# A change to a kernel

A Trainium2 kernel in raw Bass. Each change is traced through the code before it is run; then its result is given, and at the end why.

## The inputs

The reference program's inputs, by name, type and shape:

~~~text
x: float32 [6250, 256]
src: int32 [100000]
dst: int32 [100000]
edge_weight: float32 [100000]
L0_gnn_W_weight: float32 [256, 256]
L0_gnn_W_bias: float32 [256]
L0_ffn_W_ih: float32 [1024, 256]
L0_ffn_W_hh: float32 [1024, 256]
L0_ffn_b_ih: float32 [1024]
L0_ffn_b_hh: float32 [1024]
L0_ffn_W_lin: float32 [2, 256]
L0_ffn_b_lin: float32 [2]
L0_ffn_fw_att: float32 [1, 256]
L0_ffn_bw_att: float32 [1, 256]
~~~

## The kernel

This version passes the check below. Parts that the changes do not touch are left out, as marked.

~~~python
from contextlib import ExitStack
import concourse.bass as bass
from concourse import mybir
N, D, E = 6250, 256, 100000
P = 128
G4 = 4 * D
H = D // 2
EP, EC = 125, 800
NB = -(-N // P)
LASTB = N - (NB - 1) * P
TILES = (E + NB * (P - 1)) // P + 1
TU = 10
TILES = -(-TILES // TU) * TU
GB = TU // 2
SEGS, SEGL = 125, 50
WARM = 70
SU = 16
BU = 7
SHORT = (32, 64)
CH = 176
NCH = (EC - sum(SHORT)) // CH
XPR = WARM + N + WARM + SEGL
TOL = 2.0 ** -19
OU = 10
EPS = 1e-5
CLOSED = -1.0e4
def build(nc, A, out, slow_sweeps=SEGS - 1, tol=TOL):
    f32, i32, u8 = mybir.dt.float32, mybir.dt.int32, mybir.dt.uint8
    u32 = mybir.dt.uint32
    bf16 = mybir.dt.bfloat16
    ALU = mybir.AluOpType
    ACT = mybir.ActivationFunctionType
    AX = mybir.AxisListType
    ds = bass.ds
    RMAX = bass.bass_isa.ReduceOp.max
    sup_d = nc.dram_tensor("support_scratch", [NB * P, D], f32).ap()
    rec_d = nc.dram_tensor("record_scratch", [P * TILES, 3], f32).ap()
    xp_d = nc.dram_tensor("gate_input_scratch", [XPR, G4], f32).ap()
    x1_d = nc.dram_tensor("x1_scratch", [NB * P, D], f32).ap()
    with ExitStack() as ctx:
        def sb(name, shape, dt=f32):
            return ctx.enter_context(nc.sbuf_tensor(name, shape, dt))
        def pb(name, shape, dt=f32):
            return ctx.enter_context(nc.psum_tensor(name, shape, dt))
        def sem(name):
            return ctx.enter_context(nc.semaphore(name))
        big_a = sb("big_a", [P, NB + 1, D])
        big_b = sb("big_b", [P, NB + 1, D])
        big_c = sb("big_c", [P, NB + 1, D])
        consts = sb("consts_sb", [P, 5, P])
        ident, iota, before, shift, ones = (consts[:, i, :] for i in range(5))
# ... lines 52 to 72 left out
        ends_col = sb("ends_col", [NB, 1])
# ... lines 74 to 78 left out
        sums = sb("sums", [P, NB])
        var = sb("var", [P, NB])
        rstd = sb("rstd", [P, NB])
        tmp = sb("tmp", [P, NB])
# ... lines 83 to 90 left out
        taken = {"rank": 0, "later": 0}
        def part(stage, shape, dt=f32):
            size = 1
            for n in shape[1:]:
                size *= n
            at = taken[stage]
            taken[stage] += size
            view = spare[stage][0:shape[0], at:at + size]
            if dt != f32:
                view = view.bitcast(dt)
            if len(shape) == 3:
                view = view.rearrange("p (a b) -> p a b", a=shape[1])
            return view
        src_sb = part("rank", [EP, EC], i32)
        dst_sb = part("rank", [EP, EC], i32)
        bk_i = part("rank", [EP, EC], i32)
        pos_i = part("rank", [EP, EC], i32)
        w_sb = part("rank", [EP, EC])
        bk = part("rank", [EP, EC // 2]).bitcast(bf16)
        mask = part("rank", [EP, BU * EC // 2]).bitcast(bf16).rearrange("p (b c) -> p b c", b=BU)
        bk_c = part("rank", [EP, CH])
        pos_c = part("rank", [EP, CH])
        mask_c = part("rank", [EP, BU * CH // 4]).bitcast(u8).rearrange("p (b c) -> p b c", b=BU)
        cum = part("rank", [EP, BU, CH])
        pos_t = part("rank", [EP, CH], i32)
        row_t = part("rank", [EP, CH], i32)
        row_f = part("rank", [EP, CH])
        tile_iota = part("rank", [NB, TILES])
        tile_ge = part("rank", [NB, TILES])
        table_f = part("rank", [1, TILES])
        b_hh = part("later", [P, G4])
        rows = part("later", [P, TU, D])
        oneh = part("later", [P, TU, P])
        w_hh = part("later", [P, 2, G4])
# ... lines 125 to 128 left out
        h_t = part("later", [P, 2, SEGS])
# ... lines 130 to 134 left out
        run, diff, base, t_h, t_s, t_o, t_w = (late[0:SEGS, i * D:(i + 1) * D] for i in range(7))
# ... lines 136 to 138 left out
        stats = sb("stats", [P, NB, 6])
        mean = sb("mean", [P, NB])
        bank = [pb(f"bank{i}", [P, 512]) for i in range(8)]
# ... lines 142 to 149 left out
        counted = sem("edges_counted")
# ... lines 151 to 160 left out
        dgo = sem("vector_may_loop")
# ... lines 162 to 168 left out
        added = sem("tile_added")
        var_r = sem("variance_ready")
        sq = sem("sqrt_done")
# ... lines 172 to 175 left out
        pj = sem("projected")
        pr_r = sem("projection_copied")
        st0 = [sem(f"projection_stored{i}") for i in range(2)]
        xn_r2 = sem("normalised2_ready")
        xt_p2 = sem("transposed2_in_psum")
        xt_r2 = sem("transposed2_ready")
        pj2 = sem("projected2")
        pr_r2 = sem("projection2_copied")
        st2 = [sem(f"projection2_stored{i}") for i in range(2)]
        x1_r = sem("x1_ready")
        x1_st = sem("x1_stored")
        x1_ld = sem("x1_by_segment_loaded")
        pad_r = sem("pad_rows_ready")
        pad_s = sem("pad_rows_stored")
        xp_l = [sem(f"gate_input_loaded{i}") for i in range(2)]
        inj = sem("gate_input_in_psum")
        g_r = [sem(f"gates_ready{x}") for x in range(2)]
        a_if = [sem(f"act_i_f_done{x}") for x in range(2)]
        a_g = [sem(f"tanh_g_done{x}") for x in range(2)]
# ... lines 195 to 198 left out
        h_r = [sem(f"h_ready{x}") for x in range(2)]
        t_p = [sem(f"h_transposed_in_psum{x}") for x in range(2)]
        t_r = [sem(f"h_transposed_ready{x}") for x in range(2)]
# ... lines 202 to 218 left out
        STEPS = WARM + SEGL
        TSLOW = STEPS + slow_sweeps * SEGL
        @block.sync
        def _(sp):
            sp.dma_start(src_sb, A["src"].rearrange("(p c) -> p c", p=EP)).then_inc(load_s, 16)
            sp.dma_start(consts[:], A["consts"].rearrange("k p f -> p k f")).then_inc(load_c, 16)
            sp.dma_start(tile_iota, A["tile_iota"].partition_broadcast(NB)).then_inc(load_c, 16)
            sp.dma_start(dst_sb, A["dst"].rearrange("(p c) -> p c", p=EP)).then_inc(load_e, 16)
            sp.dma_start(w_sb, A["edge_weight"].rearrange("(p c) -> p c", p=EP)).then_inc(load_e, 16)
            sp.wait_ge(zeroed, 2)
            sp.dma_start(rec_d.rearrange("(p t) k -> p (t k)", p=P),
                         rec2.rearrange("p t k -> p (t k)")).then_inc(rec_zero, 16)
            sp.dma_start(big_a[:, 0:NB - 1, :], A["x"][0:(NB - 1) * P, :].rearrange("(b p) f -> p b f", p=P)
                         ).then_inc(load_x, 16)
            sp.dma_start(big_a[0:LASTB, NB - 1, :], A["x"][(NB - 1) * P:N, :]).then_inc(load_x, 16)
            for k, (name, tile) in enumerate([("w_gnn", w_gnn), ("w_ih", w_ih), ("w_hh", w_hh)]):
                sp.dma_start(tile[:, :, :], A[name].rearrange("(k p) f -> p k f", p=P)).then_inc(load_w, 16)
# ... lines 236 to 241 left out
            sp.dma_start(bw[:], A["bw"].partition_broadcast(P)).then_inc(load_w, 16)
            def store_support(t, q, nth):
                first = sp.snap(t * P) if not isinstance(t, int) else t * P
                sp.wait_ge(pr_r, t + 1)
                sp.dma_start(sup_d[ds(first, P), :], pr[:, q, 0:D]).then_inc(st0[q], 16)
            with sp.Fori(0, NB // 2) as it:
                store_support(it * 2, 0, it)
                store_support(it * 2 + 1, 1, it)
            store_support(NB - 1, 0, NB // 2)
            for q in range(2):
                sp.wait_ge(scat[q], 16 * EC // 2)
            sp.dma_start(rec2.rearrange("p t k -> p (t k)"),
                         rec_d.rearrange("(p t) k -> p (t k)", p=P)).then_inc(rec_l, 16)
            sp.wait_ge(pad_r, 1)
            sp.dma_start(xp_d[0:WARM, :], pr[0:WARM, 0, :]).then_inc(pad_s, 16)
            sp.wait_ge(x1_r, 1)
            sp.dma_start(x1_d.rearrange("(b p) f -> p b f", p=P), big_b[:, 0:NB, :]).then_inc(x1_st, 16)
            def store_gate_input(t, q):
                first = sp.snap(t * P + WARM) if not isinstance(t, int) else t * P + WARM
                sp.wait_ge(pr_r2, t + 1)
                sp.dma_start(xp_d[ds(first, P), :], pr[:, q, :]).then_inc(st2[q], 16)
            sp.wait_ge(pad_s, 16)
            with sp.Fori(0, NB // 2) as it:
                store_gate_input(it * 2, 0)
                store_gate_input(it * 2 + 1, 1)
# ... lines 267 to 270 left out
            sp.dma_start(x1s, x1_d[0:N, :].rearrange("(k l) f -> k l f", l=SEGL)).then_inc(x1_ld, 16)
            def load_gate_input(u, t, q, first=False):
                row = t if isinstance(t, int) else sp.snap(t)
                if not first:
                    sp.wait_ge(inj, u - 1)
                sp.dma_start(xp[:, q, :], xp_d[ds(row, SEGS, step=SEGL), :]).then_inc(xp_l[q], 16)
            load_gate_input(0, 0, 0, True)
            load_gate_input(1, 1, 1, True)
# ... lines 279 to 294 left out
        def _(pool):
            nc.gpsimd.memset(big_a[:, NB - 1, :], 0.0).then_inc(zeroed, 1)
            nc.gpsimd.memset(rec2, 0.0).then_inc(zeroed, 1)
            pool.wait_ge(rec_zero, 16)
            HU = SU // 2
# ... lines 300 to 307 left out
            GU = TU // 2
            for q in range(2):
                pool.wait_ge(st0[q], 16 * (NB // 2 + 1 - q))
            def gather(it):
                for q in range(2):
                    pool.wait_ge(gst, it * 2 + (q + 1))
                    pool.sem_inc(go, 1)
                    for j in range(GU):
                        s = q * GU + j
                        pool.indirect_dma_start(
                            out=rows[:, s, :], out_offset=None, in_=sup_d,
                            in_offset=bass.IndirectOffsetOnAxis(ap=stg_g[:, q, j:j + 1], axis=0)
                        ).then_inc(gat[s], 16)
            with pool.Fori(0, TILES // TU) as it:
                gather(it)
            G = nc.gpsimd
            def output(j, n):
                pool.wait_ge(terms_r, n + 1)
                if not isinstance(n, int) or n > 0:
                    pool.wait_ge(o_v, n)
                G.tensor_tensor(t_s, run, diff, ALU.mult)
                G.tensor_tensor(t_o, t_h, t_w, ALU.subtract).then_inc(terms_u, 1)
                pool.wait_ge(terms_u, n + 1)
                G.tensor_tensor(own[:, ds(j, 1), :].rearrange("k l f -> k (l f)"), t_o, t_s, ALU.add).then_inc(o_v, 1)
            pool.wait_ge(begun, 1)
            output(0, 0)
# ... lines 334 to 346 left out
        @block.scalar
        def _(act):
            HU = SU // 2
            GU = TU // 2
            def stage_scatter(it, q, first=False):
                if not first:
                    act.wait_ge(scat[q], it * (16 * HU))
                nc.scalar.copy(stg_i[:, q, :], posf[:, ds(it * SU + q * HU, HU)])
                nc.scalar.copy(stg_r[:, q, :, :], recs[:, ds(it * SU + q * HU, HU), :]).then_inc(staged, 1)
            def sqrt_var(nth):
                act.wait_ge(var_r, nth)
                nc.scalar.activation(tmp[:], var[:], ACT.Sqrt).then_inc(sq, 1)
            def copy_transposed(t, q, ready, used, out_ready, first=False):
                act.wait_ge(ready, t + 1)
                if not first:
                    act.wait_ge(used, t - 1)
                nc.scalar.copy(xt[:, q, :, :], bank[q][:, 0:2 * P].rearrange("p (k n) -> p k n", k=2)
                               ).then_inc(out_ready, 1)
            def stage_chunks(first, chunks, width):
                with act.Fori(0, chunks) as c:
                    act.wait_ge(placed, c + (done[0] + 1))
                    act.sem_inc(ago, 1)
                    with act.Fori(0, width // SU) as i:
                        stage_scatter(c * (width // SU) + i + first, 0)
                        stage_scatter(c * (width // SU) + i + first, 1)
                done[0] += chunks
            act.wait_ge(placed, 1)
            stage_scatter(0, 0, True)
            stage_scatter(0, 1, True)
            with act.Fori(1, SHORT[0] // SU) as it:
                stage_scatter(it, 0)
                stage_scatter(it, 1)
            done = [1]
            for k in range(1, len(SHORT)):
                stage_chunks(sum(SHORT[:k]) // SU, 1, SHORT[k])
            stage_chunks(sum(SHORT) // SU, 2, CH)
            sqrt_var(1)
            stage_chunks(sum(SHORT) // SU + 2 * (CH // SU), NCH - 2, CH)
            def stage_gather(it, q, first=False):
                if not first:
                    act.wait_ge(prod, it * TU + (q * GU + GU - TU))
                src = rec2[:, ds(it * TU + q * GU, GU), :]
                nc.scalar.copy(stg_g[:, q, :], src[:, :, 0])
                nc.scalar.copy(stg_w[:, q, :, :], src[:, :, 1:3]).then_inc(gst, 1)
            act.wait_ge(rec_l, 16)
            stage_gather(0, 0, True)
            stage_gather(0, 1, True)
            with act.Fori(1, TILES // TU) as it:
                stage_gather(it, 0)
                stage_gather(it, 1)
            sqrt_var(2)
            copy_transposed(0, 0, xt_p2, pj2, xt_r2, True)
            copy_transposed(1, 1, xt_p2, pj2, xt_r2, True)
            with act.Fori(1, NB // 2) as it:
                copy_transposed(it * 2, 0, xt_p2, pj2, xt_r2)
                copy_transposed(it * 2 + 1, 1, xt_p2, pj2, xt_r2)
            copy_transposed(NB - 1, 0, xt_p2, pj2, xt_r2)
            act.preload_act_table_set("sigmoid_and_others")
            def step(u, q):
                def candidate(x):
                    act.wait_ge(g_r[x], u + 1)
                    nc.scalar.activation(act_if[:, x, :], bank[2 * q + x][0:SEGS, H:3 * H], ACT.Sigmoid
                                         ).then_inc(a_if[x], 1)
                    nc.scalar.activation(gc[:, x, q, 0, :], bank[2 * q + x][0:SEGS, 0:H], ACT.Tanh
                                         ).then_inc(a_g[x], 1)
                def output_gate(x):
                    nc.scalar.activation(act_o[:, x, :], bank[2 * q + x][0:SEGS, 3 * H:4 * H], ACT.Sigmoid
                                         ).then_inc(a_o[x], 1)
                def tanh_c(x):
                    act.wait_ge(c_r[x], u + 1)
                    nc.scalar.activation(act_c[:, x, :], gc[:, x, 1 - q, 1, :], ACT.Tanh).then_inc(a_c[x], 1)
                candidate(0)
                output_gate(0)
                candidate(1)
                tanh_c(0)
                output_gate(1)
                tanh_c(1)
            with act.Fori(0, STEPS // 2) as it:
                step(it * 2, 0)
                step(it * 2 + 1, 1)
            act.wait_ge(flg, 1)
            ok = act.value_load(flag[0:1, 0:1], min_val=0, max_val=1)
            with act.If(ok == 0):
# ... lines 430 to 434 left out
        def _(dve):
            count = [0]
            def link(ins):
                count[0] += 1
                ins.then_inc(v, 1)
                dve.wait_ge(v, count[0])
            V = nc.vector
            dve.wait_ge(load_s, 16)
# ... lines 443 to 445 left out
            with dve.Fori(0, NB // BU) as g:
                n = g * 3 + count[0]
                V.tensor_scalar(num[:], iota[0:EP, ds(g * BU, BU)], 0.0, None, ALU.add).then_inc(v, 1)
                dve.wait_ge(v, n + 1)
                for b in range(BU):
                    ins = V.tensor_scalar(mask[:, b, :], bk, num[:, b:b + 1], 0.0, ALU.is_equal, ALU.add,
                                          accum_out=cnt_g[:, b:b + 1])
                ins.then_inc(v, 1)
                dve.wait_ge(v, n + 2)
                V.tensor_scalar(cnt[:, ds(g * BU, BU)], cnt_g[:], 0.0, None, ALU.add).then_inc(v, 1)
                dve.wait_ge(v, n + 3)
            count[0] += 3 * (NB // BU)
            V.memset(pos_c, 0.0).then_inc(counted, 1)
            dve.wait_ge(load_e, 32)
            link(V.tensor_scalar(pos_i, src_sb, P - 1, None, ALU.bitwise_and))
            dve.wait_ge(rec_zero, 16)
            V.tensor_copy(recs[:, :, 2], pos_i)
            V.tensor_copy(recs[:, :, 1], w_sb)
            link(V.tensor_copy(recs[:, :, 0], dst_sb))
            dve.wait_ge(prefixed, 1)
            link(V.tensor_copy(tot[:], bank[0][:, 0:NB]))
            link(V.tensor_scalar(tot_i[:], tot[:], float(P - 1), None, ALU.add))
# ... lines 468 to 471 left out
            link(V.tensor_scalar(tmp[:], tmp[:], float(P), -1.0, ALU.mult, ALU.add))
            V.tensor_tensor(pos0[:], tmp[0:EP, :], bank[1][0:EP, 0:NB], ALU.add).then_inc(ends_r, 1)
            dve.wait_ge(ends_r, 1)
            def rank(first, chunks, width):
                def wide(a):
                    return a.rearrange("p (o c) -> p o c", o=1).broadcast_to([EP, BU, width])
                def deep(a):
                    return a.rearrange("p (b o) -> p b o", o=1).broadcast_to([EP, BU, width])
                bkc, posc, post, rowt, rowf = (a[:, 0:width] for a in (bk_c, pos_c, pos_t, row_t, row_f))
                maskc, cumc = mask_c[:, :, 0:width], cum[:, :, 0:width]
                per_g = 3 + BU
                each = (NB // BU) * per_g + 6
                done = ranked[0]
                with dve.Fori(0, chunks) as c:
                    m = c * each + count[0]
                    V.tensor_scalar(bkc, bk[:, ds(c * width + first, width)], 0.0, None, ALU.add).then_inc(v, 1)
                    dve.wait_ge(v, m + 1)
                    dve.sem_inc(dgo, 1)
                    with dve.Fori(0, NB // BU) as g:
                        n = c * each + g * per_g + (count[0] + 1)
                        V.tensor_tensor(maskc, wide(bkc), deep(iota[0:EP, ds(g * BU, BU)]), ALU.is_equal
                                        ).then_inc(v, 1)
                        dve.wait_ge(v, n + 1)
                        for b in range(BU):
                            ins = V.tensor_tensor_scan(cumc[:, b, :], maskc[:, b, :], maskc[:, b, :],
                                                       pos0[:, ds(g * BU + b, 1)], ALU.add, ALU.bypass)
                        ins.then_inc(v, 1)
                        dve.wait_ge(v, n + 2)
                        V.tensor_scalar(pos0[:, ds(g * BU, BU)], cumc[:, :, width - 1], 0.0, None, ALU.add
                                        ).then_inc(v, 1)
                        for b in range(BU):
                            V.copy_predicated(posc, maskc[:, b, :], cumc[:, b, :]).then_inc(v, 1)
                            dve.wait_ge(v, n + (b + 4))
                            dve.sem_inc(dgo, 1)
                    n = c * each + (count[0] + each - 5)
                    V.tensor_copy(post, posc).then_inc(v, 1)
                    dve.wait_ge(v, n + 1)
                    V.tensor_scalar(rowt, post, 7, None, ALU.arith_shift_right).then_inc(v, 1)
                    dve.wait_ge(v, n + 2)
                    V.tensor_copy(rowf, rowt).then_inc(v, 1)
                    V.tensor_scalar(post, post, P - 1, None, ALU.bitwise_and).then_inc(v, 1)
                    dve.wait_ge(v, n + 4)
                    V.scalar_tensor_tensor(posf[:, ds(c * width + first, width)], post, float(TILES), rowf,
                                           ALU.mult, ALU.add).then_inc(placed, 1)
                    dve.wait_ge(placed, c + (done + 1))
                    dve.sem_inc(v, 1)
                count[0] += each * chunks
                ranked[0] += chunks
# ... lines 520 to 522 left out
            rank(sum(SHORT), 2, CH)
            dve.wait_ge(ends_t, 1)
            link(V.tensor_copy(ends_col[:], bank[2][0:NB, 0:1]))
            V.tensor_scalar(tile_ge, tile_iota, ends_col[:, 0:1], None, ALU.is_ge).then_inc(ge_done, 1)
            dve.wait_ge(table_s, 1)
            V.tensor_scalar(table_f[0:1, 0:512], bank[3][0:1, 0:512], float(NB - 1), float(D), ALU.min, ALU.mult)
            link(V.tensor_scalar(table_f[0:1, 512:TILES], bank[4][0:1, 0:TILES - 512], float(NB - 1), float(D),
                                 ALU.min, ALU.mult))
            link(V.tensor_copy(table[:], table_f))
            def variances(rowsin):
                with dve.Fori(0, NB // 7) as b:
                    for i in range(7):
                        V.bn_stats(stats[:, ds(b * 7 + i, 1), :].rearrange("p o k -> p (o k)"),
                                   rowsin[:, ds(b * 7 + i, 1), :].rearrange("p o f -> p (o f)"))
                link(V.memset(ends_col[:], 0.0))
                even, odd = stats[:, :, 1], stats[:, :, 4]
                V.tensor_tensor(mean[:], even, odd, ALU.add)
                V.tensor_tensor(var[:], stats[:, :, 2], stats[:, :, 5], ALU.add)
                link(V.tensor_tensor(sums[:], even, odd, ALU.subtract))
                V.tensor_scalar(mean[:], mean[:], 0.5, None, ALU.mult)
                link(V.tensor_tensor(sums[:], sums[:], sums[:], ALU.mult))
                link(V.scalar_tensor_tensor(var[:], sums[:], D / 4.0, var[:], ALU.mult, ALU.add))
                V.tensor_scalar(var[:], var[:], 1.0 / D, EPS, ALU.mult, ALU.add).then_inc(var_r, 1)
            def scales(nth):
                dve.wait_ge(sq, nth)
                link(V.reciprocal(rstd[:], tmp[:]))
                link(V.tensor_tensor(tmp[:], rstd[:], rstd[:], ALU.mult))
                link(V.tensor_tensor(tmp[:], tmp[:], var[:], ALU.mult))
                link(V.tensor_scalar(tmp[:], tmp[:], -0.5, 1.5, ALU.mult, ALU.add))
                link(V.tensor_tensor(rstd[:], rstd[:], tmp[:], ALU.mult))
            def normalise(rowsin, t, q, ready, free, first=False):
                if not first:
                    dve.wait_ge(free, t - 1)
                V.tensor_scalar(xn[:, q:q + 1, :], rowsin[:, ds(t, 1), :], mean[:, ds(t, 1)], rstd[:, ds(t, 1)],
                                ALU.subtract, ALU.mult).then_inc(ready, 1)
            def copy_transposed(t, q):
                dve.wait_ge(xt_p, t + 1)
                V.tensor_copy(xt[:, q, :, :], bank[q][:, 0:2 * P].rearrange("p (k n) -> p k n", k=2)
                              ).then_inc(xt_r, 1)
            def evacuate_support(t, q, first=False):
                dve.wait_ge(pj, t + 1)
                if not first:
                    dve.wait_ge(st0[q], t * 8 - q * 8)
                V.tensor_tensor(pr[:, q, 0:D], bank[2 + q][:, 0:D], b_gnn[:], ALU.add).then_inc(pr_r, 1)
            dve.wait_ge(load_x, 32)
            dve.wait_ge(zeroed, 1)
            variances(big_a[:, 0:NB, :])
            rank(sum(SHORT) + 2 * CH, NCH - 2, CH)
            scales(1)
            link(V.memset(big_b[:], 0.0))
            dve.wait_ge(load_w, 16 * 10)
            V.tensor_tensor(b_ih[:], b_ih[:], b_hh, ALU.add)
            normalise(big_a, 0, 0, xn_r, xt_p, True)
            normalise(big_a, 1, 1, xn_r, xt_p, True)
            copy_transposed(0, 0)
            copy_transposed(1, 1)
            normalise(big_a, 2, 0, xn_r, xt_p)
            evacuate_support(0, 0, True)
            copy_transposed(2, 0)
# ... lines 582 to 584 left out
            def support_pair(t):
                for q in range(2):
                    normalise(big_a, t + (q + 2), q, xn_r, xt_p)
                    evacuate_support(t + q, q)
                    copy_transposed(t + (q + 2), q)
# ... lines 590 to 599 left out
            for x in range(2):
                V.memset(pr[0:WARM, 0, (4 * x + 1) * H:(4 * x + 2) * H], CLOSED)
                ins = V.memset(pr[0:WARM, 0, (4 * x + 3) * H:(4 * x + 4) * H], CLOSED)
            ins.then_inc(pad_r, 1)
            GU = TU // 2
            regs = [dve.alloc_register(f"tile_block{s}") for s in range(TU)]
            acc = big_b[:].rearrange("p b f -> p (b f)")
            def onehots(it, q):
                dve.wait_ge(gst, it * 2 + q + 1)
                for j in range(GU):
                    s = q * GU + j
                    V.tensor_scalar(oneh[:, s, :], iota[:], stg_w[:, q, j, 1:2], stg_w[:, q, j, 0:1],
                                    ALU.is_equal, ALU.mult).then_inc(oh_r, 1)
            def add_tiles(it, q, vals):
                for j in range(GU):
                    s = q * GU + j
                    dve.wait_ge(prod, it * TU + (s + 1))
                    at = acc[:, ds(vals[s], D)]
                    V.tensor_tensor(at, at, bank[s % GB][:, 0:D], ALU.add).then_inc(added, 1)
                    dve.wait_ge(added, it * TU + (s + 1))
            onehots(0, 0)
            def blocks(it):
                dve.reg_load(regs, table[0:1, ds(it * TU, TU)])
                return [dve.snap(r, min_val=0, max_val=(NB - 1) * D) for r in regs]
# ... lines 624 to 626 left out
                add_tiles(it, 0, vals)
                onehots(it + 1, 0)
                add_tiles(it, 1, vals)
            last = TILES // TU - 1
            vals = blocks(last)
            onehots(last, 1)
            add_tiles(last, 0, vals)
            add_tiles(last, 1, vals)
            dve.wait_ge(pad_s, 16)
            V.tensor_tensor(big_b[:, 0:NB, :], big_b[:, 0:NB, :], big_a[:, 0:NB, :], ALU.add).then_inc(x1_r, 1)
            dve.wait_ge(x1_r, 1)
            variances(big_b[:, 0:NB, :])
            scales(2)
            def evacuate_gates(t, q, first=False):
                dve.wait_ge(pj2, t + 1)
                if not first:
                    dve.wait_ge(st2[q], t * 8 - q * 8)
                for c in range(2):
                    last = V.tensor_tensor(pr[:, q, c * 512:c * 512 + 512], bank[2 + 2 * q + c][:],
                                           b_ih[:, c * 512:c * 512 + 512], ALU.add)
                last.then_inc(pr_r2, 1)
            dve.wait_ge(pad_s, 16)
            normalise(big_b, 0, 0, xn_r2, xt_p2, True)
            normalise(big_b, 1, 1, xn_r2, xt_p2, True)
            normalise(big_b, 2, 0, xn_r2, xt_p2)
            evacuate_gates(0, 0, True)
            normalise(big_b, 3, 1, xn_r2, xt_p2)
            evacuate_gates(1, 1, True)
            with dve.Fori(1, NB // 2 - 1) as it:
                for q in range(2):
                    normalise(big_b, it * 2 + (q + 2), q, xn_r2, xt_p2)
                    evacuate_gates(it * 2 + q, q)
            normalise(big_b, NB - 1, 0, xn_r2, xt_p2)
            evacuate_gates(NB - 3, 0)
            evacuate_gates(NB - 2, 1)
            evacuate_gates(NB - 1, 0)
            V.tensor_tensor(diff, fw[0:SEGS, :], bw[0:SEGS, :], ALU.subtract).then_inc(begun, 1)
            V.tensor_tensor(b_gap[:], b_lin[:, 0:1], b_lin[:, 1:2], ALU.subtract)
            V.memset(gap, 0.0)
            V.memset(gc, 0.0)
            V.memset(h_t, 0.0).then_inc(t_r[0], 1)
            dve.wait_ge(t_r[0], 1)
            dve.sem_inc(t_r[1], 1)
            def copy_h(x, n):
                dve.wait_ge(t_p[x], n + 1)
                V.tensor_copy(h_t[:, x, :], bank[4 + x][:, 0:SEGS]).then_inc(t_r[x], 1)
            def step(u, q, extra, done=None, j=None):
                def products(x):
                    dve.wait_ge(a_if[x], u + 1)
                    V.tensor_tensor(prod2[:, x, H:2 * H], gc[:, x, q, 1, :], act_if[:, x, H:2 * H], ALU.mult)
                    dve.wait_ge(a_g[x], u + 1)
                    V.tensor_tensor(prod2[:, x, 0:H], gc[:, x, q, 0, :], act_if[:, x, 0:H], ALU.mult
                                    ).then_inc(p_r[x], 1)
                def new_c(x):
                    dve.wait_ge(p_r[x], u + 1)
                    V.tensor_tensor(gc[:, x, 1 - q, 1, :], prod2[:, x, 0:H], prod2[:, x, H:2 * H], ALU.add
                                    ).then_inc(c_r[x], 1)
                def new_h(x):
                    dve.wait_ge(a_c[x], u + 1)
                    V.tensor_tensor(h_s[:, q, x * H:(x + 1) * H], act_o[:, x, :], act_c[:, x, :], ALU.mult
                                    ).then_inc(h_r[x], 1)
                products(0)
                new_c(0)
                products(1)
                new_h(0)
                new_c(1)
                copy_h(0, u + extra)
                new_h(1)
                if done is not None:
                    compare(done)
                copy_h(1, u + extra)
                if done is not None:
                    terms(1 - q, j - 1, done - 1)
            def compare(done):
                if not isinstance(done, int) or done > 1:
                    dve.wait_ge(terms_r, done - 1)
                dve.wait_ge(dot_r, done)
                V.tensor_scalar(gate[:], bank[6][0:SEGS, 1:2], bank[6][0:SEGS, 0:1], b_gap[:, 0:1],
                                ALU.subtract, ALU.is_gt).then_inc(gate_r, 1)
            def terms(q, j, n):
                h = h_s[:, q, :]
                dve.wait_ge(gate_r, n + 1)
                if not isinstance(n, int) or n > 0:
                    dve.wait_ge(terms_u, n)
                    dve.wait_ge(terms_r, n)
                V.scalar_tensor_tensor(run, h, gate[:, 0:1], run, ALU.mult, ALU.add)
                V.scalar_tensor_tensor(t_w, h, gate[:, 0:1], fw[0:SEGS, :], ALU.mult, ALU.mult)
                V.scalar_tensor_tensor(t_h, h, 2.0, x1s[:, ds(j, 1), :].rearrange("k l f -> k (l f)"),
                                       ALU.mult, ALU.add).then_inc(terms_r, 1)
# ... lines 716 to 779 left out
        def _(pe):
# ... lines 781 to 791 left out
            def transpose_rows(t, q, ready, copied, done, first=False):
                pe.wait_ge(ready, t + 1)
                if not first:
                    pe.wait_ge(copied, t - 1)
                for k in range(2):
                    ins = nc.tensor.transpose(bank[q][:, k * P:(k + 1) * P], xn[:, q, k * P:(k + 1) * P], ident[:])
                ins.then_inc(done, 1)
            def project_support(t, q, first=False):
                pe.wait_ge(xt_r, t + 1)
                if not first:
                    pe.wait_ge(pr_r, t - 1)
                for k in range(2):
                    ins = mm(bank[2 + q][:, 0:D], xt[:, q, k, :], w_gnn[:, k, :], start=k == 0, stop=k == 1)
                ins.then_inc(pj, 1)
            def project_gates(t, q, first=False):
                pe.wait_ge(xt_r2, t + 1)
                if not first:
                    pe.wait_ge(pr_r2, t - 1)
                for c in range(2):
                    for k in range(2):
                        ins = mm(bank[2 + 2 * q + c][:], xt[:, q, k, :], w_ih[:, k, c * 512:(c + 1) * 512],
                                 start=k == 0, stop=k == 1)
                ins.then_inc(pj2, 1)
            def all_blocks(project, ready, copied, done):
                transpose_rows(0, 0, ready, copied, done, True)
# ... lines 817 to 831 left out
            all_blocks(project_support, xn_r, xt_r, xt_p)
            def tile_products(it, first=False):
                for s in range(TU):
                    pe.wait_ge(oh_r, it * TU + (s + 1))
                    pe.wait_ge(gat[s], it * 16 + 16)
                    if not (first and s < GB):
                        pe.wait_ge(added, it * TU + (s - GB + 1))
                    mm(bank[s % GB][:, 0:D], oneh[:, s, :], rows[:, s, :], start=True, stop=True).then_inc(prod, 1)
            tile_products(0, True)
            with pe.Fori(1, TILES // TU) as it:
                tile_products(it)
            all_blocks(project_gates, xn_r2, xt_r2, xt_p2)
            def inject(q, x, lo, hi):
                return mm(bank[2 * q + x][0:SEGS, lo:hi], ident[0:SEGS, 0:SEGS],
                          xp[:, q, x * 512 + lo:x * 512 + hi], start=lo == 0, stop=False)
            def inject_first(u, nth, q, first=False):
                pe.wait_ge(xp_l[q], nth * 16 + 16)
                if not first:
                    pe.wait_ge(a_o[1], u - 1)
                inject(q, 0, 0, 512)
                inject(q, 1, 0, 256)
            def inject_rest(q):
                inject(q, 1, 256, 512).then_inc(inj, 1)
            def recur(u, q, extra, late_half):
                pe.wait_ge(t_r[0], u + extra + 1)
                for k in range(2):
                    for x in range(2):
                        ins = mm(bank[2 * q + x][0:SEGS, :], h_t[:, k, :], w_hh[:, k, x * 512:(x + 1) * 512],
                                 start=False, stop=k == 1)
                        if k == 1:
                            ins.then_inc(g_r[x], 1)
                        elif x == 0 and late_half:
                            pe.wait_ge(h_r[1], u)
                            transpose_h(1 - q, 1)
                    if k == 0:
                        pe.wait_ge(t_r[1], u + extra + 1)
            def logits(k, n):
                if k == 0 and (not isinstance(n, int) or n > 0):
                    pe.wait_ge(gate_r, n)
                ins = mm(bank[6][0:SEGS, 0:2], h_t[:, k, :], w_lin[:, k, :], start=k == 0, stop=k == 1)
                if k == 1:
                    ins.then_inc(dot_r, 1)
            def transpose_h(q, x):
                nc.tensor.transpose(bank[4 + x][:, 0:SEGS], h_s[:, q, x * H:(x + 1) * H], ident[0:SEGS, 0:SEGS]
                                    ).then_inc(t_p[x], 1)
            def shift_state():
                mm(bank[7][0:SEGS, 0:D], shift[0:SEGS, 0:SEGS], h_s[:, 1, :], start=True, stop=True)
                mm(bank[7][0:SEGS, D:2 * D].rearrange("p (x f) -> p x f", x=2), shift[0:SEGS, 0:SEGS],
                   gc[:, :, 0, 1, :], start=True, stop=True).then_inc(shf, 1)
            def one(u, nth, q, extra, n=None, last=False, first=False, late_half=True):
                recur(u, q, extra, late_half)
                if n is not None:
                    logits(0, n)
                if not last:
                    inject_first(u + 1, nth, 1 - q, first)
                pe.wait_ge(h_r[0], u + 1)
                transpose_h(q, 0)
                if not last:
                    inject_rest(1 - q)
                if n is not None:
                    logits(1, n)
            def after_last(u, n, transposed):
                pe.wait_ge(h_r[1], u)
                transpose_h(1, 1)
                for x in range(2):
                    pe.wait_ge(t_r[x], transposed)
                for k in range(2):
                    logits(k, n)
                shift_state()
# ... lines 901 to 938 left out
            mm(bank[5][0:SEGS, 0:D], before[0:SEGS, 0:SEGS], run, start=True, stop=True)
            mm(bank[5][0:SEGS, D:2 * D], ones[0:SEGS, 0:SEGS], run, start=True, stop=True).then_inc(segp, 1)
def kernel(**inputs):
    import numpy as np
    import concourse.bacc as bacc
    from concourse.bass_utils import run_bass_kernel_spmd as run
    def gates_first(a):
        parts = a.reshape(4, 2, H, *a.shape[1:])
        return parts[[2, 0, 1, 3]].swapaxes(0, 1).reshape(a.shape)
    a = {k: np.asarray(val) for k, val in inputs.items()}
    consts = np.zeros((5, P, P), np.float32)
    consts[0] = np.eye(P)
    consts[1] = np.arange(P)[None, :]
    consts[2] = np.triu(np.ones((P, P)), 1)
    consts[3] = np.eye(P, k=1)
    consts[4] = 1.0
    arrays = {
        "x": a["x"], "src": a["src"], "dst": a["dst"], "edge_weight": a["edge_weight"],
        "w_gnn": a["L0_gnn_W_weight"].T, "b_gnn": a["L0_gnn_W_bias"],
        "w_ih": gates_first(a["L0_ffn_W_ih"]).T, "w_hh": gates_first(a["L0_ffn_W_hh"]).T,
        "b_ih": gates_first(a["L0_ffn_b_ih"]), "b_hh": gates_first(a["L0_ffn_b_hh"]),
        "w_lin": a["L0_ffn_W_lin"].reshape(2, 2, P).transpose(2, 1, 0).reshape(P, 4), "b_lin": a["L0_ffn_b_lin"],
        "fw": a["L0_ffn_fw_att"].reshape(D), "bw": a["L0_ffn_bw_att"].reshape(D),
        "consts": consts, "tile_iota": np.arange(TILES, dtype=np.float32),
    }
    arrays = {f"in_{k}": np.ascontiguousarray(val) for k, val in arrays.items()}
    nc = bacc.Bacc("TRN2", target_bir_lowering=False, num_devices=1)
    aps = {k[3:]: nc.dram_tensor(k, val.shape, mybir.dt.from_np(val.dtype), kind="ExternalInput").ap()
           for k, val in arrays.items()}
    out = nc.dram_tensor("out", (N, D), mybir.dt.float32, kind="ExternalOutput").ap()
# ... lines 969 to 972 left out
~~~

## The check

Each version is built for the chip and then run in the instruction-level simulator with its race detector on. The run must end, and the outputs must be finite and agree with the reference within bounds. A version can fail by a data race, a semaphore race, a deadlock, NaN or inf, wrong values, a read of memory that it has not written, or a refusal by the build. The simulator fills memory that was never written with NaN and refuses most reads of bytes that still belong to an earlier tile.

## Change 1, to the kernel above

~~~diff
--- before.py
+++ after.py
@@ -5,19 +5,22 @@
 P = 128
 G4 = 4 * D
 H = D // 2
-EP, EC = 125, 800
+EP, EC = P, -(-E // P)
+EMPTY = 64 * P
 NB = -(-N // P)
 LASTB = N - (NB - 1) * P
 TILES = (E + NB * (P - 1)) // P + 1
 TU = 10
 TILES = -(-TILES // TU) * TU
+FIRST = 9
+GROUPS = (NB - FIRST) // 4
 GB = TU // 2
 SEGS, SEGL = 125, 50
 WARM = 70
-SU = 16
+SU = 34
 BU = 7
-SHORT = (32, 64)
-CH = 176
+SHORT = (SU, 2 * SU)
+CH = 5 * SU
 NCH = (EC - sum(SHORT)) // CH
 XPR = WARM + N + WARM + SEGL
 TOL = 2.0 ** -19
@@ -110,7 +113,7 @@
         mask = part("rank", [EP, BU * EC // 2]).bitcast(bf16).rearrange("p (b c) -> p b c", b=BU)
         bk_c = part("rank", [EP, CH])
         pos_c = part("rank", [EP, CH])
-        mask_c = part("rank", [EP, BU * CH // 4]).bitcast(u8).rearrange("p (b c) -> p b c", b=BU)
+        mask_c = part("rank", [EP, BU * CH // 4 + 1]).bitcast(u8)[:, 0:BU * CH].rearrange("p (b c) -> p b c", b=BU)
         cum = part("rank", [EP, BU, CH])
         pos_t = part("rank", [EP, CH], i32)
         row_t = part("rank", [EP, CH], i32)
@@ -182,7 +185,6 @@
         pj2 = sem("projected2")
         pr_r2 = sem("projection2_copied")
         st2 = [sem(f"projection2_stored{i}") for i in range(2)]
-        x1_r = sem("x1_ready")
         x1_st = sem("x1_stored")
         x1_ld = sem("x1_by_segment_loaded")
         pad_r = sem("pad_rows_ready")
@@ -254,7 +256,7 @@
                          rec_d.rearrange("(p t) k -> p (t k)", p=P)).then_inc(rec_l, 16)
             sp.wait_ge(pad_r, 1)
             sp.dma_start(xp_d[0:WARM, :], pr[0:WARM, 0, :]).then_inc(pad_s, 16)
-            sp.wait_ge(x1_r, 1)
+            sp.wait_ge(added, TILES)
             sp.dma_start(x1_d.rearrange("(b p) f -> p b f", p=P), big_b[:, 0:NB, :]).then_inc(x1_st, 16)
             def store_gate_input(t, q):
                 first = sp.snap(t * P + WARM) if not isinstance(t, int) else t * P + WARM
@@ -353,9 +355,9 @@
                     act.wait_ge(scat[q], it * (16 * HU))
                 nc.scalar.copy(stg_i[:, q, :], posf[:, ds(it * SU + q * HU, HU)])
                 nc.scalar.copy(stg_r[:, q, :, :], recs[:, ds(it * SU + q * HU, HU), :]).then_inc(staged, 1)
-            def sqrt_var(nth):
+            def sqrt_var(n, nth):
                 act.wait_ge(var_r, nth)
-                nc.scalar.activation(tmp[:], var[:], ACT.Sqrt).then_inc(sq, 1)
+                nc.scalar.activation(tmp[:, 0:n], var[:, 0:n], ACT.Sqrt).then_inc(sq, 1)
             def copy_transposed(t, q, ready, used, out_ready, first=False):
                 act.wait_ge(ready, t + 1)
                 if not first:
@@ -373,14 +375,11 @@
             act.wait_ge(placed, 1)
             stage_scatter(0, 0, True)
             stage_scatter(0, 1, True)
-            with act.Fori(1, SHORT[0] // SU) as it:
-                stage_scatter(it, 0)
-                stage_scatter(it, 1)
             done = [1]
             for k in range(1, len(SHORT)):
                 stage_chunks(sum(SHORT[:k]) // SU, 1, SHORT[k])
             stage_chunks(sum(SHORT) // SU, 2, CH)
-            sqrt_var(1)
+            sqrt_var(NB, 1)
             stage_chunks(sum(SHORT) // SU + 2 * (CH // SU), NCH - 2, CH)
             def stage_gather(it, q, first=False):
                 if not first:
@@ -394,13 +393,17 @@
             with act.Fori(1, TILES // TU) as it:
                 stage_gather(it, 0)
                 stage_gather(it, 1)
-            sqrt_var(2)
+            sqrt_var(FIRST, 2)
             copy_transposed(0, 0, xt_p2, pj2, xt_r2, True)
             copy_transposed(1, 1, xt_p2, pj2, xt_r2, True)
-            with act.Fori(1, NB // 2) as it:
-                copy_transposed(it * 2, 0, xt_p2, pj2, xt_r2)
-                copy_transposed(it * 2 + 1, 1, xt_p2, pj2, xt_r2)
-            copy_transposed(NB - 1, 0, xt_p2, pj2, xt_r2)
+            copy_transposed(2, 0, xt_p2, pj2, xt_r2)
+            copy_transposed(3, 1, xt_p2, pj2, xt_r2)
+            with act.Fori(0, GROUPS) as g:
+                for i in range(4):
+                    copy_transposed(g * 4 + (4 + i), i % 2, xt_p2, pj2, xt_r2)
+                sqrt_var(4, g + 3)
+            for t in range(4 * GROUPS + 4, NB):
+                copy_transposed(t, t % 2, xt_p2, pj2, xt_r2)
             act.preload_act_table_set("sigmoid_and_others")
             def step(u, q):
                 def candidate(x):
@@ -455,7 +458,7 @@
                 V.tensor_scalar(cnt[:, ds(g * BU, BU)], cnt_g[:], 0.0, None, ALU.add).then_inc(v, 1)
                 dve.wait_ge(v, n + 3)
             count[0] += 3 * (NB // BU)
-            V.memset(pos_c, 0.0).then_inc(counted, 1)
+            dve.sem_inc(counted, 1)
             dve.wait_ge(load_e, 32)
             link(V.tensor_scalar(pos_i, src_sb, P - 1, None, ALU.bitwise_and))
             dve.wait_ge(rec_zero, 16)
@@ -484,6 +487,7 @@
                 done = ranked[0]
                 with dve.Fori(0, chunks) as c:
                     m = c * each + count[0]
+                    V.memset(posc, float((TILES - 1) * P))
                     V.tensor_scalar(bkc, bk[:, ds(c * width + first, width)], 0.0, None, ALU.add).then_inc(v, 1)
                     dve.wait_ge(v, m + 1)
                     dve.sem_inc(dgo, 1)
@@ -529,27 +533,27 @@
             link(V.tensor_scalar(table_f[0:1, 512:TILES], bank[4][0:1, 0:TILES - 512], float(NB - 1), float(D),
                                  ALU.min, ALU.mult))
             link(V.tensor_copy(table[:], table_f))
-            def variances(rowsin):
-                with dve.Fori(0, NB // 7) as b:
-                    for i in range(7):
-                        V.bn_stats(stats[:, ds(b * 7 + i, 1), :].rearrange("p o k -> p (o k)"),
-                                   rowsin[:, ds(b * 7 + i, 1), :].rearrange("p o f -> p (o f)"))
-                link(V.memset(ends_col[:], 0.0))
-                even, odd = stats[:, :, 1], stats[:, :, 4]
-                V.tensor_tensor(mean[:], even, odd, ALU.add)
-                V.tensor_tensor(var[:], stats[:, :, 2], stats[:, :, 5], ALU.add)
-                link(V.tensor_tensor(sums[:], even, odd, ALU.subtract))
-                V.tensor_scalar(mean[:], mean[:], 0.5, None, ALU.mult)
-                link(V.tensor_tensor(sums[:], sums[:], sums[:], ALU.mult))
-                link(V.scalar_tensor_tensor(var[:], sums[:], D / 4.0, var[:], ALU.mult, ALU.add))
-                V.tensor_scalar(var[:], var[:], 1.0 / D, EPS, ALU.mult, ALU.add).then_inc(var_r, 1)
-            def scales(nth):
+            LINKS = 9
+            def moments(rowsin, at, slot):
+                V.bn_stats(stats[:, slot, :], rowsin[:, ds(at, 1), :].rearrange("p o f -> p (o f)"))
+            def variances(n, at, then):
+                then(V.memset(ends_col[:], 0.0))
+                even, odd = stats[:, 0:n, 1], stats[:, 0:n, 4]
+                V.tensor_tensor(var[:, 0:n], stats[:, 0:n, 2], stats[:, 0:n, 5], ALU.add)
+                V.tensor_tensor(tmp[:, 0:n], even, odd, ALU.add)
+                then(V.tensor_tensor(sums[:, 0:n], even, odd, ALU.subtract))
+                V.tensor_scalar(mean[:, ds(at, n)], tmp[:, 0:n], 0.5, None, ALU.mult)
+                then(V.tensor_tensor(sums[:, 0:n], sums[:, 0:n], sums[:, 0:n], ALU.mult))
+                then(V.scalar_tensor_tensor(var[:, 0:n], sums[:, 0:n], D / 4.0, var[:, 0:n], ALU.mult, ALU.add))
+                V.tensor_scalar(var[:, 0:n], var[:, 0:n], 1.0 / D, EPS, ALU.mult, ALU.add).then_inc(var_r, 1)
+            def scales(n, at, nth, then):
                 dve.wait_ge(sq, nth)
-                link(V.reciprocal(rstd[:], tmp[:]))
-                link(V.tensor_tensor(tmp[:], rstd[:], rstd[:], ALU.mult))
-                link(V.tensor_tensor(tmp[:], tmp[:], var[:], ALU.mult))
-                link(V.tensor_scalar(tmp[:], tmp[:], -0.5, 1.5, ALU.mult, ALU.add))
-                link(V.tensor_tensor(rstd[:], rstd[:], tmp[:], ALU.mult))
+                dve.sem_inc(dgo, 1)
+                then(V.reciprocal(sums[:, 0:n], tmp[:, 0:n]))
+                then(V.tensor_tensor(tmp[:, 0:n], sums[:, 0:n], sums[:, 0:n], ALU.mult))
+                then(V.tensor_tensor(tmp[:, 0:n], tmp[:, 0:n], var[:, 0:n], ALU.mult))
+                then(V.tensor_scalar(tmp[:, 0:n], tmp[:, 0:n], -0.5, 1.5, ALU.mult, ALU.add))
+                then(V.tensor_tensor(rstd[:, ds(at, n)], sums[:, 0:n], tmp[:, 0:n], ALU.mult))
             def normalise(rowsin, t, q, ready, free, first=False):
                 if not first:
                     dve.wait_ge(free, t - 1)
@@ -566,10 +570,12 @@
                 V.tensor_tensor(pr[:, q, 0:D], bank[2 + q][:, 0:D], b_gnn[:], ALU.add).then_inc(pr_r, 1)
             dve.wait_ge(load_x, 32)
             dve.wait_ge(zeroed, 1)
-            variances(big_a[:, 0:NB, :])
+            for b in range(NB):
+                moments(big_a, b, b)
+            variances(NB, 0, link)
             rank(sum(SHORT) + 2 * CH, NCH - 2, CH)
-            scales(1)
-            link(V.memset(big_b[:], 0.0))
+            scales(NB, 0, 1, link)
+            link(V.tensor_copy(big_b[:, 0:NB, :], big_a[:, 0:NB, :]))
             dve.wait_ge(load_w, 16 * 10)
             V.tensor_tensor(b_ih[:], b_ih[:], b_hh, ALU.add)
             normalise(big_a, 0, 0, xn_r, xt_p, True)
@@ -633,10 +639,10 @@
             add_tiles(last, 0, vals)
             add_tiles(last, 1, vals)
             dve.wait_ge(pad_s, 16)
-            V.tensor_tensor(big_b[:, 0:NB, :], big_b[:, 0:NB, :], big_a[:, 0:NB, :], ALU.add).then_inc(x1_r, 1)
-            dve.wait_ge(x1_r, 1)
-            variances(big_b[:, 0:NB, :])
-            scales(2)
+            for b in range(FIRST):
+                moments(big_b, b, b)
+            variances(FIRST, 0, link)
+            scales(FIRST, 0, 2, link)
             def evacuate_gates(t, q, first=False):
                 dve.wait_ge(pj2, t + 1)
                 if not first:
@@ -652,10 +658,23 @@
             evacuate_gates(0, 0, True)
             normalise(big_b, 3, 1, xn_r2, xt_p2)
             evacuate_gates(1, 1, True)
-            with dve.Fori(1, NB // 2 - 1) as it:
-                for q in range(2):
-                    normalise(big_b, it * 2 + (q + 2), q, xn_r2, xt_p2)
-                    evacuate_gates(it * 2 + q, q)
+            def group(g, more):
+                for i in range(4):
+                    normalise(big_b, g * 4 + (4 + i), i % 2, xn_r2, xt_p2)
+                    evacuate_gates(g * 4 + (2 + i), i % 2)
+                    if more:
+                        moments(big_b, g * 4 + (FIRST + i), i)
+            with dve.Fori(0, GROUPS) as g:
+                links = [0]
+                def chain(ins):
+                    links[0] += 1
+                    ins.then_inc(v, 1)
+                    dve.wait_ge(v, g * LINKS + (count[0] + links[0]))
+                group(g, True)
+                variances(4, g * 4 + FIRST, chain)
+                scales(4, g * 4 + FIRST, g + 3, chain)
+            count[0] += GROUPS * LINKS
+            group(GROUPS, False)
             normalise(big_b, NB - 1, 0, xn_r2, xt_p2)
             evacuate_gates(NB - 3, 0)
             evacuate_gates(NB - 2, 1)
@@ -853,18 +872,20 @@
             def inject_rest(q):
                 inject(q, 1, 256, 512).then_inc(inj, 1)
             def recur(u, q, extra, late_half):
+                def product(k, x, lo, hi):
+                    return mm(bank[2 * q + x][0:SEGS, lo:hi], h_t[:, k, :], w_hh[:, k, x * 512 + lo:x * 512 + hi],
+                              start=False, stop=k == 1)
                 pe.wait_ge(t_r[0], u + extra + 1)
-                for k in range(2):
-                    for x in range(2):
-                        ins = mm(bank[2 * q + x][0:SEGS, :], h_t[:, k, :], w_hh[:, k, x * 512:(x + 1) * 512],
-                                 start=False, stop=k == 1)
-                        if k == 1:
-                            ins.then_inc(g_r[x], 1)
-                        elif x == 0 and late_half:
-                            pe.wait_ge(h_r[1], u)
-                            transpose_h(1 - q, 1)
-                    if k == 0:
-                        pe.wait_ge(t_r[1], u + extra + 1)
+                product(0, 0, 0, 256)
+                if late_half:
+                    pe.wait_ge(h_r[1], u)
+                    transpose_h(1 - q, 1)
+                product(0, 0, 256, 512)
+                product(0, 1, 0, 256)
+                pe.wait_ge(t_r[1], u + extra + 1)
+                product(1, 0, 0, 512).then_inc(g_r[0], 1)
+                product(0, 1, 256, 512)
+                product(1, 1, 0, 512).then_inc(g_r[1], 1)
             def logits(k, n):
                 if k == 0 and (not isinstance(n, int) or n > 0):
                     pe.wait_ge(gate_r, n)
@@ -945,6 +966,10 @@
     def gates_first(a):
         parts = a.reshape(4, 2, H, *a.shape[1:])
         return parts[[2, 0, 1, 3]].swapaxes(0, 1).reshape(a.shape)
+    def edges(name, empty):
+        laid = np.full(EP * EC, empty, a[name].dtype)
+        laid[:E] = a[name]
+        return laid
     a = {k: np.asarray(val) for k, val in inputs.items()}
     consts = np.zeros((5, P, P), np.float32)
     consts[0] = np.eye(P)
@@ -953,7 +978,7 @@
     consts[3] = np.eye(P, k=1)
     consts[4] = 1.0
     arrays = {
-        "x": a["x"], "src": a["src"], "dst": a["dst"], "edge_weight": a["edge_weight"],
+        "x": a["x"], "src": edges("src", EMPTY), "dst": edges("dst", 0), "edge_weight": edges("edge_weight", 0),
         "w_gnn": a["L0_gnn_W_weight"].T, "b_gnn": a["L0_gnn_W_bias"],
         "w_ih": gates_first(a["L0_ffn_W_ih"]).T, "w_hh": gates_first(a["L0_ffn_W_hh"]).T,
         "b_ih": gates_first(a["L0_ffn_b_ih"]), "b_hh": gates_first(a["L0_ffn_b_hh"]),
~~~

### Trace

1. Hunks in the diff's order.
 - Constants: EP=128, EC=782, EMPTY=8192, FIRST=9, GROUPS=10, SU=34, SHORT=(34,68), CH=170.
 - `mask_c`: 298 words, sliced to 1190 bytes.
 - Semaphore `x1_r` removed; SP waits on `added`.
 - ACT: `sqrt_var(n, nth)`, one staging loop removed, phase-2 copies regrouped.
 - DVE: `counted` by `sem_inc`; `posc` memset per chunk; `moments`/`variances`/`scales` on `stats`, `tmp`, `sums`, `mean`, `rstd`, `var`; `big_b` starts as `big_a`; phase 2 in groups of four.
 - PE: `recur` split and reordered (banks 2q, 2q+1).
 - Host: `src`, `dst`, `edge_weight` padded to 100096.

2. Sizes. 128·782=100096, so there are 96 empty edges. 782−34−68=680=4·170, so NCH=4. Staging trips: 1+2+10+10=23, and 23·34=782. `mask` has 7·782//2=2737 words = 5474 bf16 = 7·782. `bk` has 391 words = 782 bf16. 7·170=1190 bytes fits in 298·4=1192. Every other rank part with EC or CH shrinks, so the area shrinks.

3. Does the scatter staging still cover every column? The removed loop would run `Fori(1, 1)`. `stage_chunks` starts at 34//34=1 for two trips, at 102//34=3 for ten, at 13 for ten; the last is 22. The `placed` waits are 1, 2, 3–4, 5–6, matching six chunks in all. With HU=17, `scat[q]` ends at 23·17·16=6256, and SP's `16 * EC // 2` is 6256. The pool's scatter loop is left out, so its use of SU and EC is not judged.

4. Empty edges. Bucket 8192>>7=64 is exact in bf16 and outside 0..48, so neither count nor rank matches. `posc` keeps 829·128=106112, giving row 829, remainder 0, `posf`=829, inside 128·830 records. Can a real edge own tile 829? At most (100000+49·127)//128=829 tiles are filled, indices 0..828, so no. The record there is dst 0, weight 0, pos 0, and contributes zero.

5. Are the 96 records a write conflict? They lie at flat index 100000 on, which is partition 127, columns 686..781. All go to DRAM record 829. Up to 17 columns are staged per half, and ACT restages a half only after `act.wait_ge(scat[q], it * (16 * HU))`. If each column is one DMA, as in the printed gather, several writes of the same twelve bytes can be in flight unordered. The Trainium skill's DMA page says DMAs through one engine are not ordered in their writes. The bytes are identical, so the result is the same under any order. Whether the race detector resolves run-time scatter addresses cannot be read from the printed lines; the issuing lines are left out. This stays open as a risk.

6. `counted`. The old memset carried the increment. Now `dve.sem_inc(counted, 1)` follows `dve.wait_ge(v, n + 3)` of the last trip, so `cnt` is complete. `posc` now gets its first write in each chunk: the memset precedes `bkc`, whose completion is waited for at m+1 before any `copy_predicated`; VectorE is strict FIFO. The next chunk's memset comes after the waits past `V.tensor_copy(post, posc)`. The memset has no increment, so `each` still counts right.

7. Statistics. The links in `variances` are memset, subtract, square and the fused op: 4. `scales` has 5. LINKS=9 agrees. `tmp` is added before the linked subtract, read for `mean`, and two links later `var_r` rises, after which ACT overwrites `tmp`. DVE reuses `tmp` and `var` only after `sq`. `sums` is dead when the reciprocal lands there. `var_r` and `sq` take 1, 2, then g+3 up to 12 on both sides. The earlier code's final `rstd` product is the same arithmetic.

8. Does each normalise have its statistics? Group g uses blocks 4g+4..4g+7, while 0..4g+8 are ready. g=0: 4..7 of 0..8. g=5: 24..27 of 0..28. g=9: 40..43 of 0..44, then blocks 45..48 are computed. `group(10, False)` uses 44..47, then block 48. Evacuations run 0, 1, 2..45, 46, 47, 48, each with parity q. `stats` slots 0..3 are rewritten only after the preceding linked reads.

9. Can the new square roots deadlock? ACT copies 0..3, then 4g+4..4g+7, then waits `var_r`≥g+3. DVE reaches that increment after evacuation 4g+5, which needs `pj2`≥4g+6, hence copy 4g+5, which precedes the square root on ACT. ACT's copy 4g+7 needs `pj2`≥4g+6 as well, plus transpose 4g+7, whose normalise is already issued. The part of `all_blocks` with PE's order is left out. A lead of three transposes over projections would already stall DVE's unchanged order normalise(2), evacuate(0), normalise(3); with a lead of two, transpose 4g+8 comes after project 4g+5. No cycle is found. The tail on ACT is 44..48, all copies covered.

10. `big_b` starting as x. The copy is linked, and comes after `load_x` 32 and `zeroed` 1, so rows 106..127 of block 48 are zero. It sits where the memset sat, so the waits before it remain. The initial fill no longer writes block 49; the table clamps at NB−1, and the DMA that stores x1, moments and normalises stop at block 48, so none of these reads it. x is added exactly once, since the late add is gone.

11. SP's `wait_ge(added, TILES)`: one increment per tile makes 830, and each add increments on completion. The store reads finished rows; DVE only reads `big_b` afterwards. `pad_s` is requested before this wait, so DVE's `pad_s` wait does not depend on it.

12. `recur`. Bank 2q gets k=0 on 0:256 and 256:512, then k=1 whole with `g_r[0]`. Bank 2q+1 gets k=0 on 0:256, then 256:512 after the other bank's last product, then k=1 whole with `g_r[1]`. Every term occurs once with `start=False` over injected data. ACT reads bank 2q while PE writes 2q+1: distinct banks. The late read of `h_t[:, 0]` precedes `transpose_h(q, 0)` in PE order, and `copy_h(0)` waits for that transpose; the skill's PE page gives matmuls in-order start and completion. `h_t[:, 1]` is read only after the `t_r[1]` wait.

13. `dgo` gains an increment in `scales`. No printed line waits on it, and in `rank` it likewise follows a wait.

14. Weighing: arithmetic, counts and ordering all close in the printed lines. The riskiest new access is the repeated scatter to record 829; its identical bytes fix the value, but only the detector's handling of run-time addresses decides whether it is reported. The reordered `recur` closes on `copy_h`'s `t_p` wait. A pass is the likelier forecast, with a reported data race as the main alternative.

Verdict before the run: it passes the check (chance of passing: 70 in 100).

### Result

The version failed with a data race.

~~~text
RaceCondition: Single-core race (core 0)
WRITE(record_scratch) without proper synchronization with prior op WRITE(record_scratch) that updates scattered0 to 5552, but this WRITE only waited on scattered0 >= 5440. Both are SDMA packets (numbered per (queue, engine) ring, over the whole run, in the order their producers registered them): prior is packet #686 on SWDGE queue 0 (qPoolDynamic) engine 15; current is packet #687 on SWDGE queue 0 (qPoolDynamic) engine 15: same ring (engine 15), but no packet from #686 up to (not including) #687 carries DMB or WB, and a bit on the later packet itself orders nothing before it. Remedy: DMB or WB [cut]
Prior Instruction I-277 :  PL DMACopy out=[dt.float32@record_scratch_set:[[3, 106240], [1, 3]]] in=[dt.float32@stg_r_set+18:[[102, 128], [1, 3]], dt.uint32@stg_i_set+6:[[34, 128], [1, 1]], R[Pool_last_index_275]] queue=qPoolDynamic mode=Copy oob_is_err=True cce_op=AluOpType.bypass single_packet=False ant_dge_precooked=False  update:S[scattered0]+=16
Current Instruction I-280 :  PL DMACopy out=[dt.float32@record_scratch_set:[[3, 106240], [1, 3]]] in=[dt.float32@stg_r_set+21:[[102, 128], [1, 3]], dt.uint32@stg_i_set+7:[[34, 128], [1, 1]], R[Pool_last_index_278]] queue=qPoolDynamic mode=Copy oob_is_err=True cce_op=AluOpType.bypass single_packet=False ant_dge_precooked=False  update:S[scattered0]+=16
~~~

## Trying a fix

Step 5's open risk is the fault. `scattered0`'s 5440 is 20·16·17, and 5552 adds seven DMAs, so I-277 and I-280 carry columns 686 and 687, the first two empties. The remedy text is cut. `V.memset(posc, ...)` must give each empty its own record.

~~~diff
--- before.py
+++ after.py
@@ -488,5 +488,7 @@
                 with dve.Fori(0, chunks) as c:
                     m = c * each + count[0]
-                    V.memset(posc, float((TILES - 1) * P))
+                    for at in range(0, width, P):
+                        n = min(P, width - at)
+                        V.tensor_scalar(posc[:, at:at + n], iota[0:EP, 0:n], float((TILES - 1) * P), None, ALU.add)
                     V.tensor_scalar(bkc, bk[:, ds(c * width + first, width)], 0.0, None, ALU.add).then_inc(v, 1)
                     dve.wait_ge(v, m + 1)
~~~

The empties lie in the last chunk at local columns 74 to 169, which get offsets 74 to 127 and 0 to 41: 96 different records, all in unused tile 829. Positions stay exact and the records stay zero. No semaphore count or space changes. The run stopped in the scatter, so the statistics groups, the new `big_b` start and the split `recur` remain untested; a fault hidden there is the main risk. Chance of passing: 80 in 100.

The patched version passed the check.

The run confirms that the 96 empty edges, once they have different records of tile 829, pass the check; the patched version was not run on a chip. The patch cures the fault for the check and adds no wait, so the scatters may still overlap, now on different records. It gives up the single fill of `posc`: chunks of width 170 now take two instructions. The later hunks passed only together, none tested alone.

## Why change 1 failed

What decides is a rule that the Trainium skill's DMA page gives and the message applies: a later packet's write is not ordered after an earlier packet's write, even within one ring. The check applies it to addresses and not to values. Before the change, 125·800 = 100000 left no empty edge, so each record was scattered to at most once. On a chip the result is safe: every empty record is zero, over bytes already stored as zero.

On a chip. Only the checker objects to this; by the code and the pages no harm to the result on a chip follows (not run).

The trace in hindsight. Step 5 found the conflict and kept it open as a risk, but leaned on the values: "The bytes are identical, so the result is the same under any order." That settles the value, not the check, which fails two unordered writes of the same memory whatever they carry. Step 5 also left open whether scatter addresses are resolved at run time, and step 14 made that doubt lean towards a pass.

The printed code already showed most of the conflict: the `posc` memset is one constant, and `act.wait_ge(scat[q], it * (16 * HU))` counts 17 completions of 16 per half. The issuing lines are left out; with one DMA per column, which step 5 supposed and the message shows, several writes can run between waits.

Step 4 is right that no real edge owns tile 829. The patched version passed with the statistics, the new `big_b` start and the split `recur` as they were, which agrees with steps 7 to 12.

To carry over. When a change pads a scatter with dummy elements, check that they get distinct destinations, or a completion wait between DMAs that share one (within one DMA no wait can go between two writes); equal bytes keep the result right but do not make unordered writes of different DMAs pass the race check.
